# Wider keep band with slots handed out from a free list, re-timed upper-triangle uses, and prologue scratch moved out of the keep buffer

A Trainium2 kernel in raw Bass, reviewed for correctness before it was run.

## The reference

~~~python
import numpy as np
import jax
import jax.numpy as jnp
def _softmax(x, axis=-1):
    return jax.nn.softmax(x, axis=axis)
def _gelu(x):
    return jax.nn.gelu(x, approximate=True)
def _silu(x):
    return jax.nn.silu(x)
def _sigmoid(x):
    return jax.nn.sigmoid(x)
def _layernorm(x, axis=-1, eps=1e-05):
    m = jnp.mean(x, axis=axis, keepdims=True)
    v = jnp.var(x, axis=axis, keepdims=True)
    return (x - m) / jnp.sqrt(v + eps)
def _scatter_add(tgt, idx, src, axis=0):
    return tgt.at[idx].add(src)
def _segment_sum(src, seg, n):
    return jax.ops.segment_sum(src, seg, n)
kernel_name = 'mk_adj_preln_d1_adj_r2_1d6a3f'
def setup_inputs(seed: int=0):
    np.random.seed(seed)
    _w = jnp.asarray
    def _rec_inputs():
        import jax
        import jax.numpy as jnp
        _gk = jax.random.key(seed)
        x = 0.0002141 + 1 * jax.random.normal(jax.random.fold_in(_gk, 1), (8192, 64), jnp.float32)
        _a = jax.random.bernoulli(jax.random.fold_in(_gk, 2), 0.000976562, (8192, 8192))
        _a = jnp.logical_or(_a, jnp.eye(8192, dtype=bool))
        _af = _a.astype(jnp.float32)
        _af = _af * jax.random.uniform(jax.random.fold_in(_gk, 3), (8192, 8192), jnp.float32, 0.05, 1)
        adj = _af
        return (x, adj)
    x, adj = _rec_inputs()
    def _L0_gnn_setup():
        import jax, jax.numpy as jnp
        import numpy as np
        N = 6144
        D_IN = 64
        D_OUT = 64
        BN_EPS = 1e-05
        LEAKY_SLOPE = 0.01
        def _normalize_adj(A):
            n = A.shape[0]
            idx = jnp.arange(n)
            A = A.at[idx, idx].add(1.0)
            d = jax.lax.rsqrt(A.sum(axis=1))
            return d[:, None] * A * d[None, :]
        key = jax.random.key(seed)
        k_h, k_w, k_b, k_a = jax.random.split(key, 4)
        H = jax.random.normal(k_h, (N, D_IN), dtype=jnp.float32)
        W = jax.random.normal(k_w, (D_IN, D_OUT), dtype=jnp.float32) * (1.0 / np.sqrt(D_IN))
        b = jax.random.normal(k_b, (D_OUT,), dtype=jnp.float32) * 0.01
        gamma = jnp.ones((D_OUT,), dtype=jnp.float32)
        beta = jnp.zeros((D_OUT,), dtype=jnp.float32)
        A = jax.random.uniform(k_a, (N, N), dtype=jnp.float32)
        return {'H': H, 'W': W, 'b': b, 'gamma': gamma, 'beta': beta, 'A': A}
    _L0_gnn_all = _L0_gnn_setup()
    _L0_gnn_in = {k: v for k, v in _L0_gnn_all.items() if k in ('W', 'b', 'gamma', 'beta')}
    del _L0_gnn_all
    return {'x': x, 'adj': adj, 'L0_gnn_W': _L0_gnn_in['W'], 'L0_gnn_b': _L0_gnn_in['b'], 'L0_gnn_gamma': _L0_gnn_in['gamma'], 'L0_gnn_beta': _L0_gnn_in['beta']}
def reference(x, adj, L0_gnn_W, L0_gnn_b, L0_gnn_gamma, L0_gnn_beta):
    import jax
    import jax.numpy as jnp
    def _L0_gnn_ref(H, W, b, gamma, beta, A):
        import jax, jax.numpy as jnp
        import numpy as np
        N = 6144
        D_IN = 64
        D_OUT = 64
        BN_EPS = 1e-05
        LEAKY_SLOPE = 0.01
        def _normalize_adj(A):
            n = A.shape[0]
            idx = jnp.arange(n)
            A = A.at[idx, idx].add(1.0)
            d = jax.lax.rsqrt(A.sum(axis=1))
            return d[:, None] * A * d[None, :]
        A_hat = _normalize_adj(A)
        X = H @ W + b
        out = A_hat @ X
        mean = out.mean(axis=0)
        var = out.var(axis=0)
        out = (out - mean) * jax.lax.rsqrt(var + BN_EPS) * gamma + beta
        return jax.nn.leaky_relu(out, negative_slope=LEAKY_SLOPE)
    h = jnp.maximum(_layernorm(x, axis=-1), 0.0)
    x = x + _L0_gnn_ref(h, L0_gnn_W, L0_gnn_b, L0_gnn_gamma, L0_gnn_beta, adj)
    return x
_drawn_inputs = setup_inputs
def setup_inputs(seed=0):
    import zlib
    import numpy as np
    out = dict(_drawn_inputs(seed))
    spreads = {'L0_gnn_gamma': (1.0, 0.2), 'L0_gnn_beta': (0.0, 0.1)}
    factors = {'L0_gnn_b': 22.399}
    for name, (base, spread) in spreads.items():
        noise = np.random.default_rng([zlib.crc32(name.encode()), seed]).standard_normal(out[name].shape)
        drawn = base * np.exp(spread * noise) if base else spread * noise
        out[name] = jnp.asarray(drawn.astype(out[name].dtype))
    for name, factor in factors.items():
        out[name] = (out[name] * factor).astype(out[name].dtype)
    return out
~~~

## The kernel before

This version passed the check below.

~~~python
from contextlib import ExitStack
import concourse.bass as bass
from concourse import mybir
P = 128
N = 8192
F = 64
TS = 512
G = N // TS
RB = TS // P
RING = 4
DEPTH = 5
LAG = DEPTH - 1
BAND = 3
PARTS = 4
POOL_PRICE = 5.5
N_KEEP = (BAND + 1) * BAND
EARLY = {8: (0, 1), 9: (2, 3)}
EARLY_TO = 8
LAST_ROWS = (0, 12, 1, 13, 2, 14, 3, 4, 5, 6, 7, 8, 9, 10, 11)
CH = 8
CB = N // P // CH
LN_EPS = 1e-5
BN_EPS = 1e-5
SLOPE = 0.01
def make_schedule():
    steps, uses, loads, chains = [], [], [], []
    count = dict(ring=0, v=0, a=0, p=0)
    arrived = {}
    kept = {}
    busy = dict(v=0.0, a=0.0, p=0.0)
    def load(g, c, again=False):
        if c == g:
            place = ("diag", 0)
        elif not again and 0 < c - g <= BAND:
            place = ("keep", (g % (BAND + 1)) * BAND + c - g - 1)
        else:
            place = ("ring", count["ring"] % RING)
            count["ring"] += 1
        arrived[place] = arrived.get(place, 0) + 1
        loads.append(dict(g=g, c=c, place=place, nth=arrived[place], sum=None, use=None))
        if place[0] != "ring":
            kept[(g, c)] = loads[-1]
        return loads[-1]
    def new_chain(acc):
        chains.append(dict(acc=acc, uses=[]))
        return chains[-1]
    def add_use(ld, chain):
        u = dict(g=ld["g"], c=ld["c"], chain=chain, load=ld, m=len(uses))
        uses.append(u)
        chain["uses"].append(u)
        ld["use"] = u
        busy["v"] += 2.4
        busy["a"] += 1.9
        busy["p"] += 1.1
        return u
    def summed(ld):
        price = dict(v=2.4, a=2.45, p=POOL_PRICE)
        for e in busy:
            busy[e] *= 0.9
        by = "v" if ld["c"] == ld["g"] else min(price, key=lambda e: busy[e] + price[e])
        busy[by] += price[by]
        g = ld["g"]
        if by == "p":
            ld["opens"] = g not in pooled
            pooled[g] = pooled.get(g, 0) + 1
            count[by] += PARTS - ld["opens"]
        else:
            count[by] += 1 if by == "v" else RB
            ld["col"] = columns[g]
            columns[g] += 1
        ld["sum"] = (by, count[by])
    columns, pooled = [0] * G, {}
    row_chain = {}
    for g in range(G):
        row_chain[g] = new_chain(g % 2)
        lower, upper = list(range(g)), list(range(g + 1 + BAND, G)) + list(range(g + 1, min(g + 1 + BAND, G)))
        order = []
        while lower or upper:
            if len(lower) * (G - 1 - g) >= len(upper) * g and lower:
                order.append(lower.pop(0))
            else:
                order.append(upper.pop(0))
        extra = []
        if g >= 1:
            extra.append((g - 1, g - 1, False, row_chain[g - 1]))
        if g >= BAND + 1:
            chain = new_chain((g - 1) % 2)
            r = g - 1 - BAND
            extra += [(r, c, False, chain) for c in range(r + 1, r + 1 + BAND)]
        for r in EARLY.get(g, ()):
            chain = new_chain((g - 1) % 2)
            extra += [(r, c, True, chain) for c in range(r + 1 + BAND, EARLY_TO)]
        first = min(2, g - 1)
        gap = max(1, (G - 1 - BAND - first) // (len(extra) + 1))
        lowers = since = 0
        def do_extra():
            r, c, again, chain = extra.pop(0)
            ld = load(r, c, True) if again else kept[(r, c)]
            steps.append(dict(kind="use", g=r, c=c, load=ld, use=add_use(ld, chain)))
        for c in order:
            started = lowers > first or (lowers == first and c < g)
            if extra and started and (since % gap == 0 or c == g - 1 and extra[0][0:2] == (g - 1, g - 1)):
                do_extra()
            since += started
            while 0 < c - g <= BAND and any(r == g - 1 - BAND for r, *_ in extra):
                do_extra()
            ld = load(g, c)
            u = None
            if c < g:
                u = add_use(ld, row_chain[g])
                lowers += 1
            summed(ld)
            steps.append(dict(kind="tile", g=g, c=c, load=ld, use=u))
        while extra:
            do_extra()
        ld = load(g, g)
        summed(ld)
        steps.append(dict(kind="diag", g=g, c=g, load=ld, use=None, columns=columns[g], pooled=g in pooled,
                          sums_a=count["a"], sums_p=count["p"]))
    for step, then in zip(steps, steps[1:] + [None]):
        own = [step["load"]] if step["kind"] == "tile" else []
        step["sums"] = step.get("sums", []) + own
        if own and step["use"] is None and then and then["use"]:
            step["sums"], then["sums"] = [], step["sums"]
    acc = 0
    for n, g in enumerate(LAST_ROWS):
        chain = new_chain(acc)
        acc = 1 - acc
        start = (EARLY_TO if g < EARLY_TO - BAND - 1 else g + 1 + BAND) if g < G - 1 - BAND else g + 1
        for i, c in enumerate(range(start, G)):
            if n == 0 and i == 2:
                ld = kept[(G - 1, G - 1)]
                steps.append(dict(kind="use", g=G - 1, c=G - 1, load=ld, sums=[], use=add_use(ld, row_chain[G - 1])))
            ld = kept[(g, c)] if c - g <= BAND else load(g, c, True)
            steps.append(dict(kind="use", g=g, c=c, load=ld, sums=[], use=add_use(ld, chain)))
    chains.sort(key=lambda ch: ch["uses"][-1]["m"])
    rows = [ch["uses"][0]["g"] for ch in chains]
    finals = 0
    for k, ch in enumerate(chains):
        ch["k"], ch["g"] = k, rows[k]
        ch["opens"] = rows[k] not in rows[:k]
        ch["final"] = finals if rows[k] not in rows[k + 1:] else None
        finals += ch["final"] is not None
        begins = ch["uses"][0]["m"]
        before = [o["k"] for o in chains[:k] if o["acc"] == ch["acc"]]
        assert all(chains[o]["uses"][-1]["m"] < begins for o in before)
        ch["after"] = max(before, default=None)
    assert finals == G and len(uses) == G * G
    return steps, uses, loads, chains
def layer_kernel(nc, x, adj, w, b, gamma, beta, consts, out):
    fp32, fp32r = mybir.dt.float32, mybir.dt.float32r
    ACT, ALU, AX = mybir.ActivationFunctionType, mybir.AluOpType, mybir.AxisListType
    steps, uses, loads, chains = make_schedule()
    close_at = {}
    for ch in chains:
        for stage in range(1, 4):
            close_at.setdefault(ch["uses"][-1]["m"] + stage, []).append((stage, ch))
    n_uses = len(uses)
    adj_t = adj.rearrange("(g r p) (c k) -> g c p r k", p=P, r=RB, k=TS)
    x_t = x.rearrange("(n p) f -> p n f", p=P)
    out_t = out.rearrange("(n p) f -> p n f", p=P)
    NB = N // P
    with ExitStack() as ctx:
        def sb(name, shape, dt=fp32):
            return ctx.enter_context(nc.sbuf_tensor(name, shape, dt))
        def sem(name):
            return ctx.enter_context(nc.semaphore(name))
        ring = sb("ring", [P, RING, RB, TS])
        diag = sb("diag", [P, RB, TS])
        keep = sb("keep", [P, N_KEEP, RB, TS])
        y = sb("y", [P, NB, F])
        z = sb("z", [P, NB * F])
        hi = sb("hi", [P, DEPTH, TS], fp32r)
        lo = sb("lo", [P, DEPTH, TS], fp32r)
        ysplit = sb("ysplit", [P, 2, RB, 2 * F], fp32r)
        closed = sb("closed", [P, TS])
        cst = sb("cst", [P, 2 * P + F])
        ident, half, fold = cst[:, 0:P], cst[:, P:2 * P], cst[:, 2 * P:2 * P + F]
        w2 = sb("w2", [P, 2 * F])
        bias = sb("bias", [P, F])
        gam, bet = sb("gam", [P, 1]), sb("bet", [P, 1])
        junk = sb("junk", [P, 2, TS], mybir.dt.bfloat16)
        rowsum = sb("rowsum", [P, 2, RB, G + 1])
        folded_rows = sb("folded_rows", [P, 2, RB, TS // PARTS])
        deg = sb("deg", [P, G, RB])
        dinv = sb("dinv", [P, G, RB])
        power = sb("power", [P, CB])
        mean, var, rstd = sb("mean", [P, CB]), sb("var", [P, CB]), sb("rstd", [P, CB])
        xc = keep[:, N_KEEP - 1, 0].rearrange("p (b f) -> p b f", f=F)
        sq = keep[:, N_KEEP - 1, 1].rearrange("p (b f) -> p b f", f=F)
        stats = sb("stats", [P, G, 6])
        mv = sb("mv", [P, 2])
        fin = sb("fin", [P, 8])
        tail_x = keep[:, 0:2].rearrange("p a r k -> p (a r k)")
        tail_o = keep[:, 2:4].rearrange("p a r k -> p (a r k)")
        h_t = keep[:, N_KEEP - 1, 2]
        tp = [ctx.enter_context(nc.psum_tensor(f"tp{j}", [P, TS], fp32)) for j in range(DEPTH)]
        acc = [ctx.enter_context(nc.psum_tensor(f"acc{j}", [P, TS], fp32)) for j in range(2)]
        m0 = ctx.enter_context(nc.psum_tensor("m0", [P, TS], fp32))
        def tile(place):
            kind, n = place
            return diag[:] if kind == "diag" else (ring if kind == "ring" else keep)[:, n]
        ring_in = [sem(f"ring_in{s}") for s in range(RING)]
        keep_in = [sem(f"keep_in{s}") for s in range(N_KEEP)]
        diag_in = sem("diag_in")
        x_in, small_in, const_in, w_in = sem("x_in"), sem("small_in"), sem("const_in"), sem("w_in")
        w_zero = sem("w_zero")
        sums = {e: sem(f"sums_{e}") for e in "vap"}
        diag_ready = sem("diag_ready")
        tp_ready, hi_ready, lo_ready = sem("tp_ready"), sem("hi_ready"), sem("lo_ready")
        used = sem("used")
        y_hi, y_lo = sem("y_hi"), sem("y_lo")
        chain_done = sem("chain_done")
        evacuated, folded, combined = sem("evacuated"), sem("folded"), sem("combined")
        scaled, z_tp, z_stat, z_copied = sem("scaled"), sem("z_tp"), sem("z_stat"), sem("z_copied")
        deg_ready, dinv_ready, y_ready = sem("deg_ready"), sem("dinv_ready"), sem("y_ready")
        v_step, p_step = sem("v_step"), sem("p_step")
        power_set = sem("power_set")
        xc_ready, sq_ready, var_ready, rstd_ready = sem("xc_ready"), sem("sq_ready"), sem("var_ready"), sem("rstd_ready")
        h_ready, ht_tp, ht_ready, x_mm, x_ready = sem("h_ready"), sem("ht_tp"), sem("ht_ready"), sem("x_mm"), sem("x_ready")
        xl_in = sem("xl_in")
        mv_ready, mean_mm, q_ready, var_mm, bnv_ready, bnr_ready, ab_ready = (
            sem(n) for n in ("mv_ready", "mean_mm", "q_ready", "var_mm", "bnv_ready", "bnr_ready", "ab_ready"))
        affine, act_done, out_tp, out_ready, out_st = sem("affine"), sem("act_done"), sem("out_tp"), sem("out_ready"), sem("out_st")
        def wait_load(eng, ld):
            kind, n = ld["place"]
            eng.wait_ge(diag_in if kind == "diag" else (ring_in if kind == "ring" else keep_in)[n], 16 * ld["nth"])
        def in_turn(step, by, part_of_use, part_of_sum):
            parts = [(ld, r) for ld in step["sums"] if ld["sum"][0] == by for r in range(RB)]
            slots = RB if step["use"] else 1
            for j in range(slots):
                for ld, r in parts[len(parts) * j // slots:len(parts) * (j + 1) // slots]:
                    part_of_sum(ld, r)
                if step["use"]:
                    part_of_use(step["use"]["m"], j)
        def prologue(n, stage):
            n -= stage
            return n // 4 if 0 <= n < 4 * CH and n % 4 == 0 else None
        block = ctx.enter_context(nc.Block())
        @block.sync
        def _(sp):
            sp.dma_start(z[:], x_t).then_inc(x_in, 16)
            last = {}
            for ld in loads:
                before = last.get(ld["place"])
                if before is not None:
                    if before["sum"]:
                        sp.wait_ge(sums[before["sum"][0]], before["sum"][1])
                    if before["use"]:
                        sp.wait_ge(tp_ready, RB * (before["use"]["m"] + 1))
                kind, n = ld["place"]
                s = diag_in if kind == "diag" else (ring_in if kind == "ring" else keep_in)[n]
                sp.dma_start(tile(ld["place"]), adj_t[ld["g"], ld["c"]]).then_inc(s, 16)
                last[ld["place"]] = ld
            sp.wait_ge(tp_ready, RB * (1 + max(u["m"] for u in uses if u["load"]["place"][0] == "keep")))
            sp.dma_start(tail_x, x_t).then_inc(xl_in, 16)
            for t in range(CH):
                sp.wait_ge(out_ready, t + 1)
                sp.dma_start(out_t[:, CB * t:CB * (t + 1), :],
                             tail_o[:, CB * F * t:CB * F * (t + 1)]).then_inc(out_st, 16)
            sp.wait_ge(out_st, 16 * CH)
        @block.gpsimd
        def _(pool):
            nc.gpsimd.memset(power[:], -0.5).then_inc(power_set, 1)
            pool.wait_ge(power_set, 1)
            seen_groups = [0]
            def scale_group(g):
                pool.wait_ge(deg_ready, g + 1)
                nc.gpsimd.tensor_tensor(dinv[:, g], deg[:, g], power[:, 0:RB], ALU.pow).then_inc(dinv_ready, 1)
                pool.wait_ge(dinv_ready, g + 1)
                pool.wait_ge(x_ready, g // 2 + 1)
                rows = y[:, RB * g:RB * (g + 1), :]
                nc.gpsimd.tensor_tensor(rows, rows, dinv[:, g].unsqueeze(2).to_broadcast([P, RB, F]),
                                        ALU.mult).then_inc(y_ready, 1)
                pool.wait_ge(y_ready, g + 1)
            def fold_rows(ld):
                wait_load(pool, ld)
                done = ld["sum"][1] - (PARTS - ld["opens"])
                if ld["opens"] and ld["g"] >= 2:
                    pool.wait_ge(deg_ready, ld["g"] - 1)
                to, t = folded_rows[:, ld["g"] % 2], tile(ld["place"])
                part = [t[:, :, TS // PARTS * i:TS // PARTS * (i + 1)] for i in range(PARTS)]
                for i in range(ld["opens"], PARTS):
                    if done:
                        pool.wait_ge(sums["p"], done)
                    first = ld["opens"] and i == 1
                    nc.gpsimd.tensor_tensor(to, part[0] if first else to, part[i], ALU.add).then_inc(sums["p"], 1)
                    done += 1
            for n, step in enumerate(steps):
                u = step["use"]
                if u is not None:
                    m, c = u["m"], u["c"]
                    if c == u["g"]:
                        scale_group(c)
                    if m >= 2:
                        pool.wait_ge(used, RB * (m - 1))
                    rows = y[:, RB * c:RB * (c + 1), :]
                    s = ysplit[:, m % 2]
                    nc.gpsimd.tensor_scalar(s[:, :, 0:F], rows, 1.0, 0.0, ALU.mult, ALU.add).then_inc(y_hi, 1)
                    pool.wait_ge(y_hi, m + 1)
                    nc.gpsimd.tensor_tensor(s[:, :, F:2 * F], rows, s[:, :, 0:F].bitcast(fp32),
                                            ALU.subtract).then_inc(y_lo, 1)
                for ld in step["sums"]:
                    if ld["sum"][0] == "p":
                        fold_rows(ld)
                t = prologue(n, 1)
                if t is not None:
                    pool.wait_ge(var_ready, t + 1)
                    nc.gpsimd.tensor_tensor(rstd[:], var[:], power[:], ALU.pow).then_inc(rstd_ready, 1)
            pool.wait_ge(bnv_ready, 1)
            nc.gpsimd.tensor_tensor(fin[:, 3:4], fin[:, 2:3], power[:, 0:1], ALU.pow).then_inc(bnr_ready, 1)
        @block.tensor
        def _(pe):
            def transposes(u, j):
                v = RB * u["m"] + j
                if j == 0:
                    if u["load"]["place"][0] == "diag":
                        pe.wait_ge(diag_ready, u["g"] + 1)
                    else:
                        wait_load(pe, u["load"])
                if v >= DEPTH:
                    pe.wait_ge(lo_ready, v - DEPTH + 1)
                for r in range(RB):
                    last = nc.tensor.transpose(tp[v % DEPTH][:, P * r:P * (r + 1)],
                                               tile(u["load"]["place"])[:, r, P * j:P * (j + 1)], ident)
                last.then_inc(tp_ready, 1)
            def products(u, j):
                m, ch = u["m"], u["chain"]
                first, last = u is ch["uses"][0], u is ch["uses"][-1]
                bank = acc[ch["acc"]][:]
                v = RB * m + j
                if j == 0:
                    pe.wait_ge(y_lo, m + 1)
                    if first and ch["after"] is not None:
                        pe.wait_ge(evacuated, ch["after"] + 1)
                pe.wait_ge(hi_ready, v + 1)
                nc.tensor.matmul(bank, ysplit[:, m % 2, j, :], hi[:, v % DEPTH, :],
                                 start=first and j == 0, stop=False)
                pe.wait_ge(lo_ready, v + 1)
                nc.tensor.matmul(bank, ysplit[:, m % 2, j, :], lo[:, v % DEPTH, :],
                                 start=False, stop=last and j == RB - 1).then_inc(used, 1)
            def close(stage, ch):
                k, g, f = ch["k"], ch["g"], ch["final"]
                if stage == 2:
                    pe.wait_ge(evacuated, k + 1)
                    if k >= 1:
                        pe.wait_ge(combined, k)
                        if before := [o["final"] for o in chains[:k] if o["final"] is not None]:
                            pe.wait_ge(z_copied, before[-1] + 1)
                    else:
                        pe.wait_ge(x_ready, CH)
                    for r in range(RB):
                        last = nc.tensor.matmul(m0[:, F * r:F * (r + 1)], closed[:, P * r:P * (r + 1)], fold,
                                                start=True, stop=True)
                    last.then_inc(folded, 1)
                if stage == 3 and f is not None:
                    pe.wait_ge(scaled, f + 1)
                    for r in range(2):
                        last = nc.tensor.transpose(m0[:, P * r:P * (r + 1)],
                                                   z[:, 2 * P * g + P * r:2 * P * g + P * (r + 1)], ident)
                    last.then_inc(z_tp, 1)
            pe.wait_ge(const_in, 16)
            u_done = 0
            for n, step in enumerate(steps):
                t = prologue(n, 3)
                if t is not None:
                    pe.wait_ge(h_ready, t + 1)
                    if t >= 1:
                        pe.wait_ge(x_ready, t)
                    for r in range(RB):
                        last = nc.tensor.transpose(m0[:, P * r:P * (r + 1)],
                                                   xc[:, 2 * r:2 * r + 2, :].rearrange("p b f -> p (b f)"), ident)
                    last.then_inc(ht_tp, 1)
                t = prologue(n, 4)
                if t is not None:
                    if t == 0:
                        pe.wait_ge(w_in, 32)
                    pe.wait_ge(ht_ready, t + 1)
                    for r in range(RB):
                        last = nc.tensor.matmul(m0[:, P * r:P * (r + 1)], h_t[:, P * r:P * (r + 1)], w2[:],
                                                start=True, stop=True)
                    last.then_inc(x_mm, 1)
                u = step["use"]
                if u is None:
                    continue
                for j in range(RB):
                    transposes(u, j)
                    v = RB * u["m"] + j - LAG
                    if v >= 0:
                        products(uses[v // RB], v % RB)
                for stage, ch in close_at.get(u["m"], ()):
                    close(stage, ch)
            for v in range(RB * n_uses - LAG, RB * n_uses):
                products(uses[v // RB], v % RB)
            for m in range(n_uses, n_uses + 3):
                for stage, ch in close_at.get(m, ()):
                    close(stage, ch)
            pe.wait_ge(mv_ready, 1)
            pe.wait_ge(z_copied, G)
            nc.tensor.matmul(m0[:, 0:1], half, mv[:, 0:1], start=True, stop=True).then_inc(mean_mm, 1)
            pe.wait_ge(q_ready, 1)
            nc.tensor.matmul(m0[:, 0:1], half, fin[:, 1:2], start=True, stop=True).then_inc(var_mm, 1)
            for t in range(CH):
                pe.wait_ge(act_done, t + 1)
                if t >= DEPTH:
                    pe.wait_ge(out_ready, t - DEPTH + 1)
                for r in range(RB):
                    at = CB * F * t + P * r
                    last = nc.tensor.transpose(tp[t % DEPTH][:, P * r:P * (r + 1)], z[:, at:at + P], ident)
                last.then_inc(out_tp, 1)
        @block.scalar
        def _(act):
            act.dma_start(cst[:], consts).then_inc(const_in, 16)
            act.wait_ge(w_zero, 1)
            act.dma_start(w2[0:F, 0:F], w).then_inc(w_in, 16)
            act.dma_start(w2[F:P, F:P], w).then_inc(w_in, 16)
            act.dma_start(bias[:], b.unsqueeze(0).to_broadcast([P, F])).then_inc(small_in, 16)
            for s, v in ((gam, gamma), (bet, beta)):
                for half_at in (0, F):
                    act.dma_start(s[half_at:half_at + F, :], v.unsqueeze(1)).then_inc(small_in, 16)
            def close(stage, ch):
                k, g, f = ch["k"], ch["g"], ch["final"]
                if stage == 1:
                    act.wait_ge(used, RB * (ch["uses"][-1]["m"] + 1))
                    if k >= 1:
                        act.wait_ge(folded, k)
                    nc.scalar.activation(closed[:], acc[ch["acc"]][:], ACT.Copy).then_inc(evacuated, 1)
                if stage == 3 and f is not None:
                    act.wait_ge(z_stat, f + 1)
                    nc.scalar.activation(z[:, 2 * P * g:2 * P * (g + 1)], m0[:, 0:2 * P],
                                         ACT.Copy).then_inc(z_copied, 1)
            def round_hi(m, j):
                v = RB * m + j
                act.wait_ge(tp_ready, v + 1)
                if v >= DEPTH:
                    act.wait_ge(used, v - DEPTH + 1)
                nc.scalar.activation(hi[:, v % DEPTH, :], tp[v % DEPTH][:], ACT.Copy).then_inc(hi_ready, 1)
            def sum_rows(ld, r):
                g, c = ld["g"], ld["col"]
                if r == 0:
                    wait_load(act, ld)
                    if g >= 2:
                        act.wait_ge(deg_ready, g - 1)
                done = ld["sum"][1] - RB + r
                if done >= 2:
                    act.wait_ge(sums["a"], done - 1)
                nc.scalar.activation(junk[:, r % 2, :], tile(ld["place"])[:, r, :], ACT.Copy,
                                           accum_out=rowsum[:, g % 2, r, c:c + 1]).then_inc(sums["a"], 1)
            for n, step in enumerate(steps):
                u = step["use"]
                in_turn(step, "a", round_hi, sum_rows)
                t = prologue(n, 0)
                if t is not None:
                    act.wait_ge(xc_ready, t + 1)
                    nc.scalar.activation(sq, xc, ACT.Square).then_inc(sq_ready, 1)
                t = prologue(n, 3)
                if t is not None:
                    act.wait_ge(ht_tp, t + 1)
                    if t >= 1:
                        act.wait_ge(x_mm, t)
                    nc.scalar.activation(h_t, m0[:], ACT.Copy).then_inc(ht_ready, 1)
                if u is not None:
                    for stage, ch in close_at.get(u["m"], ()):
                        close(stage, ch)
            for m in range(n_uses, n_uses + 3):
                for stage, ch in close_at.get(m, ()):
                    close(stage, ch)
            act.wait_ge(ab_ready, 1)
            for t in range(CH):
                part = z[:, CB * F * t:CB * F * (t + 1)]
                nc.scalar.activation(part, part, ACT.Identity, bias=fin[:, 6:7],
                                     scale=fin[:, 5:6]).then_inc(affine, 1)
        @block.vector
        def _(dve):
            nc.vector.memset(w2[:], 0.0).then_inc(w_zero, 1)
            own = [0]
            def link(ins):
                own[0] += 1
                ins.then_inc(v_step, 1)
                dve.wait_ge(v_step, own[0])
            def close(stage, ch):
                k, g, f = ch["k"], ch["g"], ch["final"]
                zg = z[:, 2 * P * g:2 * P * (g + 1)]
                if stage == 2:
                    dve.wait_ge(folded, k + 1)
                    rows = zg.rearrange("p (r f) -> p r f", f=F)
                    new = m0[:, 0:2 * P].rearrange("p (r f) -> p r f", f=F)
                    if ch["opens"]:
                        ins = nc.vector.tensor_copy(zg, m0[:, 0:2 * P])
                    else:
                        ins = nc.vector.tensor_tensor(rows, new, rows, ALU.add)
                    ins.then_inc(combined, 1)
                    if f is not None:
                        dve.wait_ge(combined, k + 1)
                        dve.wait_ge(dinv_ready, g + 1)
                        nc.vector.tensor_tensor(rows, rows, dinv[:, g].unsqueeze(2).to_broadcast([P, RB, F]),
                                                ALU.mult).then_inc(scaled, 1)
                if stage == 3 and f is not None:
                    dve.wait_ge(z_tp, f + 1)
                    nc.vector.bn_stats(stats[:, f, :], m0[:, 0:2 * P]).then_inc(z_stat, 1)
            def take_lo(m, j):
                v = RB * m + j
                dve.wait_ge(hi_ready, v + 1)
                if v >= DEPTH:
                    dve.wait_ge(used, v - DEPTH + 1)
                nc.vector.tensor_tensor(lo[:, v % DEPTH, :], tp[v % DEPTH][:], hi[:, v % DEPTH, :].bitcast(fp32),
                                        ALU.subtract).then_inc(lo_ready, 1)
            def sum_rows(ld, r):
                if r == 0:
                    wait_load(dve, ld)
                at = rowsum[:, ld["g"] % 2, r, ld["col"]:ld["col"] + 1]
                ins = nc.vector.tensor_reduce(at, tile(ld["place"])[:, r, :], AX.X, ALU.add)
                if r == RB - 1:
                    ins.then_inc(sums["v"], 1)
            for n, step in enumerate(steps):
                u, g, c = step["use"], step["g"], step["c"]
                in_turn(step, "v", take_lo, sum_rows)
                if step["kind"] == "diag":
                    wait_load(dve, step["load"])
                    for r in range(RB):
                        at = diag[:, r, P * r:P * (r + 1)]
                        last = nc.vector.tensor_tensor(at, at, ident, ALU.add)
                    last.then_inc(diag_ready, 1)
                    dve.wait_ge(diag_ready, g + 1)
                    sums_at, columns = rowsum[:, g % 2], step["columns"]
                    nc.vector.tensor_reduce(sums_at[:, :, columns - 1:columns], diag[:], AX.X,
                                            ALU.add).then_inc(sums["v"], 1)
                    dve.wait_ge(sums["v"], step["load"]["sum"][1])
                    dve.wait_ge(sums["a"], step["sums_a"])
                    if step["pooled"]:
                        dve.wait_ge(sums["p"], step["sums_p"])
                        link(nc.vector.tensor_reduce(sums_at[:, :, columns:columns + 1], folded_rows[:, g % 2],
                                                     AX.X, ALU.add))
                        columns += 1
                    nc.vector.tensor_reduce(deg[:, g].unsqueeze(2), sums_at[:, :, 0:columns], AX.X,
                                            ALU.add).then_inc(deg_ready, 1)
                t = prologue(n, 0)
                if t is not None:
                    xs = z[:, CB * F * t:CB * F * (t + 1)].rearrange("p (b f) -> p b f", f=F)
                    if t == 0:
                        dve.wait_ge(x_in, 16)
                        dve.wait_ge(const_in, 16)
                        dve.wait_ge(small_in, 80)
                    else:
                        dve.wait_ge(ht_tp, t)
                    link(nc.vector.tensor_reduce(mean[:].unsqueeze(2), xs, AX.X, ALU.add))
                    link(nc.vector.tensor_scalar(mean[:], mean[:], 1.0 / F, None, ALU.mult))
                    nc.vector.tensor_tensor(xc, xs, mean[:].unsqueeze(2).to_broadcast([P, CB, F]),
                                            ALU.subtract).then_inc(xc_ready, 1)
                t = prologue(n, 1)
                if t is not None:
                    dve.wait_ge(sq_ready, t + 1)
                    link(nc.vector.tensor_reduce(var[:].unsqueeze(2), sq, AX.X, ALU.add))
                    nc.vector.tensor_scalar(var[:], var[:], 1.0 / F, LN_EPS, ALU.mult, ALU.add).then_inc(var_ready, 1)
                t = prologue(n, 2)
                if t is not None:
                    dve.wait_ge(rstd_ready, t + 1)
                    link(nc.vector.tensor_scalar(xc, xc, 0.0, None, ALU.max))
                    nc.vector.tensor_tensor(xc, xc, rstd[:].unsqueeze(2).to_broadcast([P, CB, F]),
                                            ALU.mult).then_inc(h_ready, 1)
                t = prologue(n, 5)
                if t is not None:
                    dve.wait_ge(x_mm, t + 1)
                    nc.vector.tensor_tensor(y[:, CB * t:CB * (t + 1), :],
                                            m0[:].rearrange("p (b f) -> p b f", f=F),
                                            bias[:].unsqueeze(1).to_broadcast([P, CB, F]), ALU.add).then_inc(x_ready, 1)
                if u is not None:
                    for stage, ch in close_at.get(u["m"], ()):
                        close(stage, ch)
            for m in range(n_uses, n_uses + 3):
                for stage, ch in close_at.get(m, ()):
                    close(stage, ch)
            dve.wait_ge(z_stat, G)
            nc.vector.bn_aggr(mv[:], stats[:].rearrange("p g s -> p (g s)")).then_inc(mv_ready, 1)
            dve.wait_ge(mean_mm, 1)
            dve.wait_ge(mv_ready, 1)
            link(nc.vector.tensor_copy(fin[:, 4:5], m0[:, 0:1]))
            link(nc.vector.tensor_tensor(fin[:, 0:1], mv[:, 0:1], fin[:, 4:5], ALU.subtract))
            link(nc.vector.tensor_tensor(fin[:, 1:2], fin[:, 0:1], fin[:, 0:1], ALU.mult))
            nc.vector.tensor_tensor(fin[:, 1:2], fin[:, 1:2], mv[:, 1:2], ALU.add).then_inc(q_ready, 1)
            dve.wait_ge(var_mm, 1)
            nc.vector.tensor_scalar(fin[:, 2:3], m0[:, 0:1], BN_EPS, None, ALU.add).then_inc(bnv_ready, 1)
            dve.wait_ge(bnr_ready, 1)
            link(nc.vector.tensor_tensor(fin[:, 5:6], fin[:, 3:4], gam[:], ALU.mult))
            link(nc.vector.tensor_tensor(fin[:, 7:8], fin[:, 4:5], fin[:, 5:6], ALU.mult))
            nc.vector.tensor_tensor(fin[:, 6:7], bet[:], fin[:, 7:8], ALU.subtract).then_inc(ab_ready, 1)
            def leaky(t):
                dve.wait_ge(affine, t + 1)
                part = z[:, CB * F * t:CB * F * (t + 1)]
                nc.vector.scalar_tensor_tensor(part, part, SLOPE, part, ALU.mult, ALU.max).then_inc(act_done, 1)
            leaky(0)
            dve.wait_ge(xl_in, 16)
            for t in range(CH):
                if t + 1 < CH:
                    leaky(t + 1)
                dve.wait_ge(out_tp, t + 1)
                span = slice(CB * F * t, CB * F * (t + 1))
                nc.vector.tensor_tensor(tail_o[:, span], tp[t % DEPTH][:], tail_x[:, span],
                                        ALU.add).then_inc(out_ready, 1)
def kernel(x, adj, L0_gnn_W, L0_gnn_b, L0_gnn_gamma, L0_gnn_beta):
    import numpy as np
    import concourse.bacc as bacc
    from concourse.bass_utils import run_bass_kernel_spmd
    eye = np.eye(P, dtype=np.float32)
    same = np.tile(np.eye(F, dtype=np.float32), (2, 1))
    consts = np.concatenate([eye, 0.5 * np.tile(same, (1, 2)), same], axis=1)
    arrays = {"x": x, "adj": adj, "w": L0_gnn_W, "b": L0_gnn_b, "gamma": L0_gnn_gamma, "beta": L0_gnn_beta,
              "consts": consts}
    arrays = {f"{k}_dram": np.ascontiguousarray(v) for k, v in arrays.items()}
    nc = bacc.Bacc("TRN2", target_bir_lowering=False, num_devices=1)
    args = [nc.dram_tensor(k, v.shape, mybir.dt.from_np(v.dtype), kind="ExternalInput").ap()
            for k, v in arrays.items()]
    out = nc.dram_tensor("out_dram", (N, F), mybir.dt.float32, kind="ExternalOutput").ap()
    layer_kernel(nc, *args, out)
    return run_bass_kernel_spmd(nc, [arrays], core_ids=[0]).results[0]["out_dram"]
~~~

## The change

The change lets the twelve kept tiles come from up to six columns right of the diagonal. A slot goes to whichever tile arrives while one is free, and returns to the list as soon as its tile has been used. Kept tiles are consumed one column at a time up to column 7 and in column pairs later, and whatever is missing from columns up to 7 is loaded again once, in group 8. This should cut the number of adjacency tiles read from HBM twice. Since all keep slots now fill early, the layer-norm scratch moves into the last two chunks of `y`, and `h_t` gets its own tensor.

~~~diff
--- before.py
+++ after.py
@@ -9,14 +9,14 @@
 RB = TS // P
 RING = 4
 DEPTH = 5
 LAG = DEPTH - 1
-BAND = 3
+BAND = 6
 PARTS = 4
 POOL_PRICE = 5.5
-N_KEEP = (BAND + 1) * BAND
-EARLY = {8: (0, 1), 9: (2, 3)}
-EARLY_TO = 8
+N_KEEP = 12
+SINGLY = 6
+AGAIN_AT = 8
 LAST_ROWS = (0, 12, 1, 13, 2, 14, 3, 4, 5, 6, 7, 8, 9, 10, 11)
 CH = 8
 CB = N // P // CH
 LN_EPS = 1e-5
@@ -27,13 +27,16 @@
     count = dict(ring=0, v=0, a=0, p=0)
     arrived = {}
     kept = {}
     busy = dict(v=0.0, a=0.0, p=0.0)
+    free = list(range(N_KEEP))
+    def used_in(c):
+        return c + 1 if c <= SINGLY else c + 1 + (c + 1) % 2
     def load(g, c, again=False):
         if c == g:
             place = ("diag", 0)
-        elif not again and 0 < c - g <= BAND:
-            place = ("keep", (g % (BAND + 1)) * BAND + c - g - 1)
+        elif not again and 0 < c - g <= BAND and free:
+            place = ("keep", free.pop(0))
         else:
             place = ("ring", count["ring"] % RING)
             count["ring"] += 1
         arrived[place] = arrived.get(place, 0) + 1
@@ -69,9 +72,9 @@
             ld["col"] = columns[g]
             columns[g] += 1
         ld["sum"] = (by, count[by])
     columns, pooled = [0] * G, {}
-    row_chain = {}
+    row_chain, done_again = {}, set()
     for g in range(G):
         row_chain[g] = new_chain(g % 2)
         lower, upper = list(range(g)), list(range(g + 1 + BAND, G)) + list(range(g + 1, min(g + 1 + BAND, G)))
         order = []
@@ -82,28 +85,32 @@
                 order.append(upper.pop(0))
         extra = []
         if g >= 1:
             extra.append((g - 1, g - 1, False, row_chain[g - 1]))
-        if g >= BAND + 1:
-            chain = new_chain((g - 1) % 2)
-            r = g - 1 - BAND
-            extra += [(r, c, False, chain) for c in range(r + 1, r + 1 + BAND)]
-        for r in EARLY.get(g, ()):
-            chain = new_chain((g - 1) % 2)
-            extra += [(r, c, True, chain) for c in range(r + 1 + BAND, EARLY_TO)]
+        for r in range(g - 1):
+            columns_now = [c for c in range(r + 1, g) if used_in(c) == g and (r, c) in kept]
+            if g == AGAIN_AT:
+                again_now = [c for c in range(r + 1, g) if (r, c) not in kept]
+                done_again |= {(r, c) for c in again_now}
+            else:
+                again_now = []
+            chain = new_chain((g - 1) % 2) if columns_now + again_now else None
+            extra += [(r, c, c in again_now, chain) for c in columns_now + again_now]
         first = min(2, g - 1)
         gap = max(1, (G - 1 - BAND - first) // (len(extra) + 1))
         lowers = since = 0
         def do_extra():
             r, c, again, chain = extra.pop(0)
             ld = load(r, c, True) if again else kept[(r, c)]
+            if ld["place"][0] == "keep":
+                free.append(ld["place"][1])
             steps.append(dict(kind="use", g=r, c=c, load=ld, use=add_use(ld, chain)))
         for c in order:
             started = lowers > first or (lowers == first and c < g)
             if extra and started and (since % gap == 0 or c == g - 1 and extra[0][0:2] == (g - 1, g - 1)):
                 do_extra()
             since += started
-            while 0 < c - g <= BAND and any(r == g - 1 - BAND for r, *_ in extra):
+            while extra and 0 < c - g <= BAND:
                 do_extra()
             ld = load(g, c)
             u = None
             if c < g:
@@ -125,14 +132,15 @@
     acc = 0
     for n, g in enumerate(LAST_ROWS):
         chain = new_chain(acc)
         acc = 1 - acc
-        start = (EARLY_TO if g < EARLY_TO - BAND - 1 else g + 1 + BAND) if g < G - 1 - BAND else g + 1
-        for i, c in enumerate(range(start, G)):
+        rest = [c for c in range(g + 1, G) if (g, c) not in done_again and not (
+            (g, c) in kept and used_in(c) < G)]
+        for i, c in enumerate(rest):
             if n == 0 and i == 2:
                 ld = kept[(G - 1, G - 1)]
                 steps.append(dict(kind="use", g=G - 1, c=G - 1, load=ld, sums=[], use=add_use(ld, row_chain[G - 1])))
-            ld = kept[(g, c)] if c - g <= BAND else load(g, c, True)
+            ld = kept[(g, c)] if (g, c) in kept else load(g, c, True)
             steps.append(dict(kind="use", g=g, c=c, load=ld, sums=[], use=add_use(ld, chain)))
     chains.sort(key=lambda ch: ch["uses"][-1]["m"])
     rows = [ch["uses"][0]["g"] for ch in chains]
     finals = 0
@@ -185,16 +193,15 @@
         deg = sb("deg", [P, G, RB])
         dinv = sb("dinv", [P, G, RB])
         power = sb("power", [P, CB])
         mean, var, rstd = sb("mean", [P, CB]), sb("var", [P, CB]), sb("rstd", [P, CB])
-        xc = keep[:, N_KEEP - 1, 0].rearrange("p (b f) -> p b f", f=F)
-        sq = keep[:, N_KEEP - 1, 1].rearrange("p (b f) -> p b f", f=F)
+        xc, sq = y[:, (CH - 1) * CB:CH * CB, :], y[:, (CH - 2) * CB:(CH - 1) * CB, :]
         stats = sb("stats", [P, G, 6])
         mv = sb("mv", [P, 2])
         fin = sb("fin", [P, 8])
         tail_x = keep[:, 0:2].rearrange("p a r k -> p (a r k)")
         tail_o = keep[:, 2:4].rearrange("p a r k -> p (a r k)")
-        h_t = keep[:, N_KEEP - 1, 2]
+        h_t = sb("h_t", [P, TS])
         tp = [ctx.enter_context(nc.psum_tensor(f"tp{j}", [P, TS], fp32)) for j in range(DEPTH)]
         acc = [ctx.enter_context(nc.psum_tensor(f"acc{j}", [P, TS], fp32)) for j in range(2)]
         m0 = ctx.enter_context(nc.psum_tensor("m0", [P, TS], fp32))
         def tile(place):
@@ -457,9 +464,9 @@
                 if t is not None:
                     act.wait_ge(ht_tp, t + 1)
                     if t >= 1:
                         act.wait_ge(x_mm, t)
-                    nc.scalar.activation(h_t, m0[:], ACT.Copy).then_inc(ht_ready, 1)
+                    nc.scalar.activation(h_t[:], m0[:], ACT.Copy).then_inc(ht_ready, 1)
                 if u is not None:
                     for stage, ch in close_at.get(u["m"], ()):
                         close(stage, ch)
             for m in range(n_uses, n_uses + 3):
~~~

## The check

The check is the build for the chip, then a run in the instruction-level simulator with its race detector on. The run must end, and the outputs must be finite and agree with the reference within bounds. The ways it can end:

A. it passes
B. a data race: two accesses to the same memory (SBUF, PSUM or DRAM) that nothing orders, a PSUM bank conflict among them
C. a semaphore race: a wait that different increments can meet, or an increment or clear that is not ordered with a wait and can change what the wait sees
D. deadlock or hang: instructions wait on each other for ever, whether the build finds the cycle, the simulator stops, or the run times out
E. NaN or inf turns up in an output or on the way
F. wrong values: finite, but they differ from the reference by more than the check allows
G. a read of memory that was never written or still holds another tile's data, or an access out of bounds
H. the build refuses the kernel: no space, an operand or instruction that the hardware rules do not allow, or a check of the builder such as low-precision accumulation
I. the chip stops the program with an error

## The review, before the run

**Scratch inside `y` (riskiest overlap).** `xc` is `y[:, 56:64]` and `sq` is `y[:, 48:56]`, which are also the results of chunks 7 and 6.
- Chunk 6 is written at step 29 (stage 5). The last `sq`, for t=7, is written by ScalarE at step 28.
- At step 29 VectorE runs stage 1 before stage 5. It waits `sq_ready` 8, and the `var` reduction sits in `link`, so it has finished before stage 5 overwrites those bytes.
- Chunk 7 is written at step 33 after `x_mm` 8. That follows `ht_ready` 8, `ht_tp` 8 and so the last transposes of `xc`.
- GpSimd touches only `y[:, 0:4]` before then.
- `h_t` is still guarded by `act.wait_ge(x_mm, t)`.

**First fold.** `close(2)` of chain 0 waits `x_ready` 8. It runs at m=2. Group 0 has 16 steps and group 1 has 17, so m=2 is step 33, after TensorE's own prologue work at steps 31 and 32. This is unchanged.

**Free list, worked through.**
- Group 0 takes slots 0–5 and group 1 takes 6–11.
- Group 2 frees slot 0 and keeps only (2,3).
- Groups 3 to 8 free and refill 2, 3, 3, 4, 4 and 4 slots.
- Group 9 keeps nothing. Group 10 frees six and keeps five, and group 11 takes the sixth.
- Group 12 frees six and keeps three; group 13 keeps two; group 14 frees five and keeps (14,15).

A slot is appended only in `do_extra`, so its use precedes the next load in schedule order. SP waits both `before["sum"]` and `tp_ready` for that use. `nth` counts per place, and a slot is not refilled until every reader has finished, so `keep_in` waits are unambiguous.

**Coverage.** Upper tiles:
- Kept uses in groups 2–7 are 1+2+3+3+4+4.
- Group 8 has 4 kept and 7 loaded again: (0,7), (2,4..7), (3,6), (3,7).
- Groups 10, 12 and 14 add 6+6+5, giving 45.
- The tail lists sum to 75.

Together these make 120, so the `G * G` assertion holds. No tail row is empty, since column 15 is always in `rest`.

**Readiness of `y`.** `(g-1, g-1)` heads `extra`, so `scale_group(g-1)` precedes every use of column g-1. For pairs, the lower column was scaled a group earlier.

**Chains and accumulators.** Extras use bank `(g-1) % 2` after `row_chain[g-1]` ends on it. `row_chain[g+1]` starts on that bank only after the extras drain, so the chain assertion holds.

Consecutive single-use chains on one bank are the newest pattern, as in group 8. Take a chain ending at use m.
- ScalarE evacuates it at m+1 and needs `used` 4(m+1). TensorE issues that product at m+1, j=3.
- ScalarE also needs the previous fold, which TensorE does at the end of m+1 at the latest.
- The next chain's first product comes no earlier than m+2, j=0, and waits `evacuated`.

There is no cycle. `close_at` lists (3,k-1), (2,k), (1,k+1) in that order on all engines, so `m0` and `closed` stay serialized.

**SP order.** Every load waits only on uses or sums from earlier steps. A sum is deferred by at most one step, never past the diagonal. The seven repeated ring loads in group 8 are safe.

**Tail.** (13,14) and (14,15) hold slots 0 and 1 until the last rows. SP waits for the largest keep use before `tail_x`. The sums are ordered through `deg_ready`, `scale_group` and `y_lo`. VectorE writes `tail_o` only after `xl_in`.

**Space.** The tensors sum to about 210,592 bytes per partition, up 2,048. The Trainium skill's SBUF page gives about 208 KiB usable, or 212,992. PSUM is still eight banks.

**Numerics.** The hi/lo split is unchanged and only the grouping of partial sums differs. `rowsum` needs at most 17 columns.

The place deserving least trust is the run of short chains before the first band load in group 8. SBUF headroom comes next.

Chances: A 90%, B 3%, C 1%, D 2%, E 0.5%, F 1%, G 0.5%, H 1.5%, I 0.5%.

Forecast: A

## The result

The version passed the check.

## An earlier try

An earlier version of this change failed with a data race:

~~~text
RaceCondition: Single-core race (core 0)
WRITE(keep) without proper synchronization with prior op READ(keep) which is DVE instruction #91, but this WRITE is only synchronized with DVE instructions through #90. The current op is SDMA packets on HWDGE queue of SP (qSPDynamicHW) engines 0,1,2,3,4,5,6,7,8,9,10,11,12,13,14,15 (#31 on engine 0).
Prior Instruction I-17578 : DVE TensorReduce wait:S[sq_ready]>=6 out=[dt.float32@var_set:[[8, 128], [1, 8]]] in=[dt.float32@keep_set+23040:[[24576, 128], [64, 8], [1, 64]]] op=AluOpType.add axis=AxisListType.X  update:S[v_step]++1
Current Instruction I-98 :  SP DMACopy out=[dt.float32@keep_set+22528:[[24576, 128], [512, 4], [1, 512]]] in=[dt.float32@adj_dram_set+4197888:[[8192, 128], [1048576, 4], [1, 512]]] queue=qSPDynamicHW mode=Copy oob_is_err=True cce_op=AluOpType.bypass single_packet=False ant_dge_precooked=True  update:S[keep_in11]+=16
~~~

From that version to this one:

~~~diff
--- before.py
+++ after.py
@@ -194,14 +194,13 @@
         dinv = sb("dinv", [P, G, RB])
         power = sb("power", [P, CB])
         mean, var, rstd = sb("mean", [P, CB]), sb("var", [P, CB]), sb("rstd", [P, CB])
-        xc = keep[:, N_KEEP - 1, 0].rearrange("p (b f) -> p b f", f=F)
-        sq = keep[:, N_KEEP - 1, 1].rearrange("p (b f) -> p b f", f=F)
+        xc, sq = y[:, (CH - 1) * CB:CH * CB, :], y[:, (CH - 2) * CB:(CH - 1) * CB, :]
         stats = sb("stats", [P, G, 6])
         mv = sb("mv", [P, 2])
         fin = sb("fin", [P, 8])
         tail_x = keep[:, 0:2].rearrange("p a r k -> p (a r k)")
         tail_o = keep[:, 2:4].rearrange("p a r k -> p (a r k)")
-        h_t = keep[:, N_KEEP - 1, 2]
+        h_t = sb("h_t", [P, TS])
         tp = [ctx.enter_context(nc.psum_tensor(f"tp{j}", [P, TS], fp32)) for j in range(DEPTH)]
         acc = [ctx.enter_context(nc.psum_tensor(f"acc{j}", [P, TS], fp32)) for j in range(2)]
         m0 = ctx.enter_context(nc.psum_tensor("m0", [P, TS], fp32))
@@ -466,7 +465,7 @@
                     act.wait_ge(ht_tp, t + 1)
                     if t >= 1:
                         act.wait_ge(x_mm, t)
-                    nc.scalar.activation(h_t, m0[:], ACT.Copy).then_inc(ht_ready, 1)
+                    nc.scalar.activation(h_t[:], m0[:], ACT.Copy).then_inc(ht_ready, 1)
                 if u is not None:
                     for stage, ch in close_at.get(u["m"], ()):
                         close(stage, ch)
~~~

## Which parts matter

Each of these was run through the same check:

- the change without its part at lines 196 to 461 (from `h_t = keep[:, N_KEEP - 1, 2]`) of the kernel before: failed with a data race ("RaceCondition: Single-core race (core 0) / WRITE(keep) without proper synchronization with prior op READ(keep) which is PE instruction #77, but this WRITE is only synchronized with PE instructions through #76. The current op is SDMA packets on HWDGE queue of SP (qSPDynamicHW) engines 0,1,2,3,4,5,6,7,8,9,10,11,12,13,14,15 (#31 on engine 0). / Prior Instruction I-2699 :  PE Matmult wait:S[ht_ready]>=5 out=[dt.float32@m0_set:[[512, 128], [1, 128]]] in=[dt.float32@w2_set:[[128, 128], [1, 128]], dt.float32@keep_set+23552:[[24576, 128], [1, 128]]] start_tensor")

## Why

**What the runs decide.** In the kernel before, `xc`, `sq` and `h_t` were views of keep slot `N_KEEP - 1`, that is slot 11. The old place formula gives slot 11 first to tile (3,6): `(3 % 4) * 3 + 6 - 3 - 1` is 11. Group 0 has 16 steps and groups 1 and 2 have 17 each, so group 3 starts at step 50. The prologue's last stage runs at step 33. That gap was a product of the old numbering, and no wait in SP's code names it.

The free list removes the gap. Group 0 takes slots 0–5 and group 1 takes 6–11, so slot 11 goes to (1,7), at step 31. SP issues that load earlier still:
- It is preceded by 18 ring loads, and the last of them waits for the 14th, tile (1,11), whose sum is at step 21.
- Slots 6–11 have no earlier tile, so `before` is None and SP adds no wait for them.

The earlier try fails exactly there. The write at `keep_set+22528` is the start of slot 11, and the source offset 4197888 is 512 rows plus 3584 columns, tile (1,7). The unordered read waits `sq_ready` for 6, so t=5, whose `var` reduction sits at step 21. Its offset 23040 is the old `sq`.

With `xc` and `sq` moved but `h_t` left in keep, the check still failed. A TensorE read at `keep_set+23552`, the old `h_t`, with `ht_ready` at 5 (t=4, step 20), was not ordered with a keep write. Relocating `h_t` is therefore necessary. Moving `xc` alone or `sq` alone: not run.

**Why `y` is a safe home.** No DMA writes `y`. Its writers are VectorE's stages and `scale_group`, apart from ScalarE's `Square` into `sq`.
- `sq` is chunk 6. Its last read is at step 29, stage 1, under `link(nc.vector.tensor_reduce(var[:].unsqueeze(2), sq, AX.X, ALU.add))`. Chunk 6 is written at step 29, stage 5, later in the same VectorE loop body.
- `xc` is chunk 7. TensorE last reads it at step 31. Chunk 7 is written at step 33 behind `dve.wait_ge(x_mm, t + 1)`, and `x_mm` 8 follows `ht_ready` 8 and `ht_tp` 8.
- GpSimd reads columns 12 and up only after `pool.wait_ge(x_ready, g // 2 + 1)`.

Swapping the two views would by the code put `xc` under the chunk 6 write at step 29, before stage 2 of t=7 reads it at step 30, which destroys values still needed. Using chunk 5 for `sq` would let the `Square` of t=7 at step 28 overwrite results written at step 25. Neither was run.

`h_t` is rewritten only after `act.wait_ge(x_mm, t)`, so TensorE has finished with the previous chunk.

**Slot reuse.** `free.append(ld["place"][1])` runs where the use is scheduled, before any load that can take the slot. SP then waits `sums[...]` and `tp_ready` for that tile, so each refill follows both readers and waits only on earlier steps. Freeing the slot at the sum instead would not hide the later use, since `add_use` still fills `before["use"]`; by the code SP would then wait, before the refill, for a use scheduled after it, which can deadlock. No such run is shown.

**Coverage and chains.** The 38 kept uses before the tail, seven repeats and 75 tail uses make 120 upper tiles, and `len(uses) == G * G` guards the count.

**Not settled.** The free list, the pairing of columns and the short chains in group 8 are not varied separately in any run shown. Their safety rests on the code and the single pass.

## On a chip

A simulator pass leaves open what the chip's real timing and its `fp32r` rounding in the hi/lo split would do. The DMA page says that only the full semaphore increment shows the data has landed, and the waits here use multiples of 16; nothing shown ran this kernel on a chip.

## The review in hindsight

The forecast of A was right. The step that decided it is the first section: the review placed `sq` at step 29 and `xc` at step 33, and found VectorE's program order with `link`, and `x_mm` 8, between the last scratch read and the overwrite. The two failed runs show that scratch placement was a real danger.

Its free-list trace was also right, down to slots 0 and 1 for tiles (13,14) and (14,15). That trace says group 1 takes slots 6–11, but the review did not draw the consequence: slot 11 was the old scratch, so the move out of `keep` was compulsory and not merely tidy.

It put the least trust in the short chains of group 8, where no run shows a fault. The SBUF total of 210,592 is 80 bytes above the plain sum of the declared shapes, 210,512, and the review does not say what rounding it applied. Either figure is under 212,992.

## What to carry to other kernels

When a change alters which slot of a buffer is filled when, list every view that borrows that buffer for scratch. Ask what orders each borrowed read and write with the new first fill, because a first load has no previous tile to wait for. Moving only some of the borrowed views was not enough here: the run with `h_t` left behind still raced. When scratch moves into a buffer that will hold results, find what orders every scratch read and write of each view, on every engine, before the write of the result that shares its bytes.
